# A change to a kernel

A Trainium2 kernel in raw Bass. Each change is traced through the code before it is run; then its result is given, and at the end why.

## The inputs

The reference program's inputs, by name, type and shape:

~~~text
x: float32 [4, 1024, 256]
ctx_1024: float32 [4, 77, 256]
mask_BxS2_bk0: bool [4, 77]
L0_attn_wq: float32 [1024, 256]
L0_attn_wk: float32 [1024, 256]
L0_attn_wv: float32 [1024, 256]
L0_attn_wo: float32 [256, 1024]
L0_xattn_Wq: float32 [256, 256]
L0_xattn_bq: float32 [256]
L0_xattn_Wkv: float32 [256, 512]
L0_xattn_bkv: float32 [512]
L0_xattn_Wo: float32 [256, 256]
L0_xattn_bo: float32 [256]
L0_ffn_w_red: float32 [256, 16]
L0_ffn_wg: float32 [8, 16]
L0_ffn_W1: float32 [8, 256, 512]
L0_ffn_b1: float32 [8, 512]
L0_ffn_W2: float32 [8, 512, 256]
L0_ffn_b2: float32 [8, 256]
L1_attn_W_qkv: float32 [256, 192]
L1_attn_b_qkv: float32 [192]
L1_attn_W_out: float32 [64, 256]
L1_attn_b_out: float32 [256]
L1_xattn_in_proj_weight: float32 [256, 768]
L1_xattn_in_proj_bias: float32 [768]
L1_xattn_out_proj_weight: float32 [256, 256]
L1_xattn_out_proj_bias: float32 [256]
L1_ffn_w_r: float32 [256, 1]
L1_ffn_b_r: float32 [1]
L1_ffn_W1: float32 [256, 1024]
L1_ffn_b1: float32 [1024]
L1_ffn_W2: float32 [1024, 256]
L1_ffn_b2: float32 [256]
~~~

## The kernel

This version passes the check below. Parts that the changes do not touch are left out, as marked.

~~~python
from contextlib import ExitStack
import concourse.bass as bass
from concourse import mybir
F32 = mybir.dt.float32
F32R = mybir.dt.float32r
BF16 = mybir.dt.bfloat16
I32 = mybir.dt.int32
ALU = mybir.AluOpType
ACT = mybir.ActivationFunctionType
AX = mybir.AxisListType
P = 128
D = 256
# ... lines 13 to 15 left out
        self.sems = sems
# ... lines 17 to 20 left out
    def inc(self, name, n=1):
        self.count[name] = self.count.get(name, 0) + n
    def at(self, name, back=0):
        value = self.count.get(name, 0) - back
        if self.reg is not None and self.per.get(name, 0):
            assert value > 0 or self.mute, name
            return self.reg * self.per[name] + value
        return value
# ... lines 29 to 40 left out
class Writer(Tally):
    def __init__(self, nc, eng, role, sems, weights=0):
        super().__init__(sems)
        self.nc, self.eng, self.role = nc, eng, role
        self.weights = weights
    def on(self, role):
        return self.role == role and not self.mute
    def wait(self, name, value):
        if isinstance(value, int) and value <= 0:
            return
        self.eng.wait_ge(self.sems[name], value)
# ... lines 52 to 59 left out
    def link(self, ins, name):
        if ins is not None:
            ins.then_inc(self.sems[name], 1)
        self.inc(name)
        if ins is not None:
            self.wait(name, self.at(name))
class Room:
    def __init__(self, nc, ctx, tag):
        self.nc, self.ctx, self.tag = nc, ctx, tag
        self.sems = []
# ... lines 70 to 73 left out
    def sb(self, name, shape, dt=F32):
        return self.ctx.enter_context(self.nc.sbuf_tensor(f"{self.tag}_{name}", shape, dt))
    def ps(self, name, shape, dt=F32):
        return self.ctx.enter_context(self.nc.psum_tensor(f"{self.tag}_{name}", shape, dt))
    def sem(self, name):
        self.sems.append(self.nc.alloc_semaphore(name=f"{self.tag}_{name}"))
        return self.sems[-1]
class Choice(Room):
    def __init__(self, nc, ctx, X, B, w_r, b_r, W1, b1, W2, b2):
        super().__init__(nc, ctx, "h")
        NT = X.shape[1]
        self.X, self.B, self.TB = X, B, NT // B
        self.S = S = self.TB * P
        self.KEEP = S // 2
        self.w_r, self.b_r, self.W1, self.b1, self.W2, self.b2 = w_r, b_r, W1, b1, W2, b2
        TB, H = self.TB, W1.shape[1]
        self.onesb = self.sb("onesb", [P, P], BF16)
        self.trib = self.sb("trib", [P, P], BF16)
        self.place = self.sb("place", [P, TB], I32)
# ... lines 93 to 106 left out
        self.before = self.sb("before", [P, TB + 1])
# ... lines 108 to 112 left out
        self.at = self.sb("at", [P, NT], I32)
# ... lines 114 to 120 left out
    def constants(self, eng):
# ... lines 122 to 124 left out
        eng.iota(self.place[:, :], [[P, self.TB]], base=0, channel_multiplier=1).then_inc(self.s["cst"], 1)
        eng.wait_ge(self.s["cst"], 4)
        eng.affine_select(out=self.trib[:, :], in_=self.trib[:, :], compare_op=ALU.is_ge, fill=0.0, base=-1,
                          pattern=[[1, P]], channel_multiplier=-1).then_inc(self.s["cst"], 1)
        eng.tensor_copy(self.li[:, :], self.place[:, :]).then_inc(self.s["cst"], 1)
# ... lines 130 to 136 left out
    def weigh(self, w, b, k):
# ... lines 138 to 140 left out
        if w.on("vector"):
# ... lines 142 to 144 left out
            w.eng.tensor_tensor(self.prod[:, :, :], self.X[:, t:t + 2, :], self.wrow[:, :].unsqueeze(1).to_broadcast([P, 2, D]),
                                ALU.mult).then_inc(self.s["pr"], 1)
            w.eng.wait_ge(self.s["pr"], n + 1)
# ... lines 148 to 173 left out
    def choose(self, w, b):
        TB = self.TB
        cols = slice(b * TB, (b + 1) * TB)
        if w.on("vector"):
# ... lines 178 to 183 left out
            w.eng.tensor_scalar(self.f[:, cols], self.sel[:, cols], -1.0, 2.0, ALU.mult, ALU.add).then_inc(self.s["sel"], 1)
    def rank(self, w, b, ps):
        TB = self.TB
        w.eng.wait_ge(self.s["selb"], b + 1)
        w.eng.matmul(ps[:, 0:TB + 1], self.trib[:, :], self.selb[:, b, :], start=True, stop=False)
        for t in range(TB):
            last = w.eng.matmul(ps[:, t + 1:TB + 1], self.onesb[:, :], self.selb[:, b, t:t + 1].to_broadcast([P, TB - t]),
                                start=False, stop=t == TB - 1)
        return last
    def places(self, w, b):
        TB, k = self.TB, 5 * b
        cols = slice(b * TB, (b + 1) * TB)
        if w.on("vector"):
            w.eng.scalar_tensor_tensor(out=self.u[:, :], in0=self.li[:, :], scalar=self.before[:, TB:TB + 1],
                                       in1=self.before[:, 0:TB], op0=ALU.add, op1=ALU.subtract).then_inc(self.s["pd"], 1)
            w.eng.wait_ge(self.s["pd"], k + 1)
            w.eng.tensor_tensor(self.d0[:, :], self.before[:, 0:TB], self.u[:, :], ALU.subtract).then_inc(self.s["pd"], 1)
            w.eng.wait_ge(self.s["pd"], k + 2)
            w.eng.tensor_tensor(self.d1[:, :], self.d0[:, :], self.sel[:, cols], ALU.mult).then_inc(self.s["pd"], 1)
# ... lines 203 to 205 left out
            w.eng.tensor_copy(self.at[:, cols], self.dest[:, :]).then_inc(self.s["at"], 1)
# ... lines 207 to 227 left out
def layer0_self_attention(nc, x, wqT, wkT, wvT, woT, y):
    TOK = x.shape[0]
    HD = 64
    SEG = wqT.shape[1] // HD
    ROWS = SEG * HD
    GH = 4
    GT = GH * HD
    NG = TOK // GT
    KC = ROWS // P
    SCALE = HD ** -0.5
    RING = 4
    XB = 3
    with ExitStack() as ctx:
# ... lines 241 to 253 stand in the diff
        qB = m.sb("qB", [P, 2, ROWS], F32R)
        kA = m.sb("kA", [P, 2, ROWS], F32R)
        kB = m.sb("kB", [P, 2, ROWS], F32R)
        vd = m.sb("vd", [P, 2, KC, HD])
# ... lines 258 to 264 stand in the diff
        rec = m.sb("rec", [P, 512])
        inv = m.sb("inv", [P, 512 // 32])
        oT = m.sb("oT", [P, 2, KC, P])
        res = m.sb("res", [P, 2, D])
        bst = m.sb("bst", [P, 2, 6])
        mv = m.sb("mv", [P, 2, 2])
        rstd = m.sb("rstd", [P, 2, 4])
        zero = m.sb("zero", [P, 1])
        mhalf = m.sb("mhalf", [P, 1])
        eps = m.sb("eps", [P, 1])
        idle = m.sb("idle", [1, 1])
        psS = m.ps("psS", [P, 2, 2, 512])
# ... lines 277 to 297 stand in the diff
                row, slot = w.fixed(g % NG * GT), w.fixed(g % XB)
                w.waits(("var", w.at("var")), ("mi", w.at("mi")))
                w.eng.dma_start(xg[:, bass.ds(slot, 1), :, :],
                                x[bass.ds(row, GT), :].rearrange("(t p) c -> p t c", p=P)).then_inc(sems["x"], 16)
                w.eng.dma_start(xs[:, :, :], x[bass.ds(row, GT), :].rearrange("(t p) c -> p t c", p=P))\
# ... lines 303 to 312 stand in the diff
                w.wait("md", w.at("md", back[0]))
                w.wait("ma", w.at("ma", back[1]))
                if kind == "T":
                    w.wait("x", w.at("x"))
                    for cc in range(2):
                        for tt in range(2):
                            last = w.eng.transpose(ps[:, (2 * cc + tt) * P:(2 * cc + tt + 1) * P],
                                                   xs[:, tt, cc * P:(cc + 1) * P], ident[:, :])
                elif kind in "QK":
                    wt = wq if kind == "Q" else wk
                    c = what[1]
                    if what == ("Q", 0) or what == ("K", 0):
                        w.wait("w" + kind.lower(), 16)
                    for cc in range(2):
                        last = w.eng.matmul(ps[:, 0:GT], wt[:, cc, c * P:(c + 1) * P], xT[:, cc, :],
# ... lines 328 to 338 stand in the diff
                        last = w.eng.matmul(ps[q * HD:(q + 1) * HD, :], ones[:, :], total[:, buf, q * 512:(q + 1) * 512],
                                            start=True, stop=True)
                elif kind == "O":
                    w.wait("w", 16)
                    w.wait("ot", w.at("ot"))
                    for c in range(KC):
                        last = w.eng.matmul(ps[:, 0:D], oT[:, buf, c, :], wo[:, c, :], start=c == 0, stop=c == KC - 1)
                last.then_inc(sems["mi"], 1)
            w.inc("mi")
# ... lines 348 to 354 stand in the diff
                src = ps[:, 0:GT].rearrange("p (h t) -> p h t", t=HD)
                def dst(t):
# ... lines 357 to 369 stand in the diff
            elif kind == "V":
                _, tt, c2 = what
                if w.on("scalar"):
                    w.wait("bv", w.at("bv"))
                    w.wait("mi", w.at("mi"))
                    w.eng.activation(vg[:, tt, c2 * 512:(c2 + 1) * 512], ps[:, :], ACT.Copy).then_inc(sems["ma"], 1)
            elif kind == "S":
                if w.on("vector"):
                    w.wait("mi", w.at("mi"))
                    w.eng.transpose(turned[:, :], ps[:, :]).then_inc(sems["md"], 1)
            elif kind == "O":
                if w.on("vector"):
                    w.wait("mi", w.at("mi"))
                    w.wait("yo", w.at("yo"))
                    xr = xg[:, bass.ds(G % XB, 1), buf, :].rearrange("p a c -> p (a c)")
                    w.eng.tensor_tensor(res[:, buf, :], ps[:, 0:D], xr, ALU.add).then_inc(sems["md"], 1)
                    w.wait("md", w.at("md", -1))
                if w.on("vector"):
                    w.link(w.eng.bn_stats(bst[:, buf, :], res[:, buf, :]), "dv")
                    w.eng.memset(idle[:, :], 0.0)
                    w.eng.bn_aggr(mv[:, buf, :], bst[:, buf, :]).then_inc(sems["var"], 1)
# ... lines 391 to 393 left out
            w.inc("ma" if kind in "TV" else "md")
        def root(w, buf):
            if w.on("gpsimd"):
                w.wait("y", w.at("y"))
                w.wait("var", w.at("var"))
                w.link(w.eng.tensor_tensor(rstd[:, buf, 0:1], mv[:, buf, 1:2], eps[:, :], ALU.add), "pl")
                w.link(w.eng.tensor_tensor(rstd[:, buf, 1:2], rstd[:, buf, 0:1], mhalf[:, :], ALU.pow), "pl")
                w.link(w.eng.tensor_tensor(rstd[:, buf, 2:3], mv[:, buf, 0:1], rstd[:, buf, 1:2], ALU.mult), "pl")
                w.eng.tensor_tensor(rstd[:, buf, 3:4], zero[:, :], rstd[:, buf, 2:3], ALU.subtract).then_inc(sems["rstd"], 1)
# ... lines 403 to 405 left out
        def norm_out(w, G, buf):
            if w.on("scalar"):
                w.wait("rstd", w.at("rstd"))
                w.eng.activation(res[:, buf, :], res[:, buf, :], ACT.Identity, bias=rstd[:, buf, 3:4],
                                 scale=rstd[:, buf, 1:2]).then_inc(sems["y"], 1)
            w.inc("y")
            if w.on("sync"):
                row = w.fixed(G * GT + buf * P)
                w.waits(("y", w.at("y")))
                w.eng.dma_start(y[bass.ds(row, P), :], res[:, buf, :]).then_inc(sems["yo"], 16)
            w.inc("yo", 16)
        def build(w, gbuf, j, b):
            if w.on("sync"):
                gbuf = w.fixed(gbuf)
                w.waits(("md", w.at("md")), ("s", w.at("s")))
                for t, rows, src, n in ((qA, 0, qhi, "a"), (kA, 0, khi, "a"), (qA, HD, qhi, "a"), (kA, HD, klo, "a"),
                                        (kB, HD, khi, "b"), (qB, HD, qlo, "b")):
                    for par in range(2):
                        w.eng.dma_start(t[rows:rows + HD, b, par * 512:(par + 1) * 512].bitcast(F32),
                                        src[par * HD:(par + 1) * HD, bass.ds(gbuf, 1), j, :].bitcast(F32)).then_inc(sems[f"{n}{b}"], 16)
            w.inc(f"a{b}", 8 * 16)
            w.inc(f"b{b}", 4 * 16)
        def build_v(w, j, b):
            if w.on("sync"):
                w.waits(("ma", w.at("ma")), ("pv", w.at("pv", 1)))
                tt, half = j // 2, j % 2
                for c2 in range(2):
                    w.eng.dma_start(vd[c2 * HD:(c2 + 1) * HD, b, :, :],
                                    vg[half * HD:(half + 1) * HD, tt, c2 * 512:(c2 + 1) * 512]
                                    .rearrange("p (k d) -> p k d", d=HD)).then_inc(sems["bv"], 16)
            w.inc("bv", 2 * 16)
        def largest(w, i, b, back=(0, 0)):
            u, half = i // 2, i % 2
# ... lines 439 to 445 stand in the diff
                w.wait("mxr", w.at("mxr", 1))
                w.eng.matmul(psX[:, half, :], qA[:, b, u * P:(u + 1) * P], kA[:, b, half * 512:(half + 1) * 512],
                             start=True, stop=True).then_inc(sems["mx"], 1)
            w.inc("mx")
            if w.on("vector"):
                w.wait("mx", w.at("mx"))
                w.eng.tensor_reduce(nmax[:, half, u:u + 1], psX[:, half, :], AX.X, ALU.max, negate=True)\
                    .then_inc(sems["mxr"], 1)
            w.inc("mxr")
        def max_rows(w, b):
            if w.on("tensor"):
                w.wait("mxr", w.at("mxr"))
                for half in range(2):
                    last = w.eng.transpose(psX[0:KC, 0, half * P:(half + 1) * P], nmax[:, half, :], ident[:, :])
                last.then_inc(sems["mt"], 1)
# ... lines 461 to 473 stand in the diff
            if w.on("tensor"):
                if a == 0:
                    if kc == 0:
                        w.wait(f"b{b}", w.at(f"b{b}"))
                    w.wait("e", w.at("e", 1))
                elif kc == 0:
                    w.wait("mb", w.at("mb"))
                kt, qt = (kB, qB) if a else (kA, qA)
                for q in range(2):
                    last = w.eng.matmul(psS[:, half, q, :], kt[:, b, kc * P:(kc + 1) * P], qt[:, b, q * 512:(q + 1) * 512],
                                        start=a == 0, stop=a == 1)
                if a:
                    last.then_inc(sems["s"], 1)
# ... lines 487 to 490 left out
            if w.on("scalar"):
                w.wait("s", w.at("s"))
                w.wait("pv", w.at("pv", {0: 3, 1: 2}.get(kc, 1 - kc % 2)))
                w.wait("ad", w.at("ad", 3 if kc in (0, 5, 6, 7) else 2))
                w.eng.activation(pr[:, n, :], psS[:, half, :, :].rearrange("p a b -> p (a b)"), ACT.Exp, scale=SCALE)\
                    .then_inc(sems["e"], 1)
            w.inc("e")
        def add_up(w, kc, buf):
            if kc == 0:
                return
            n = (w.count["e"] - 1) % RING
            if w.on("gpsimd"):
                w.wait("e", w.at("e"))
                if kc == 1:
# ... lines 505 to 507 left out
                first = pr[:, (n - 1) % RING, :] if kc == 1 else total[:, buf, :]
                w.eng.tensor_tensor(total[:, buf, :], first, pr[:, n, :], ALU.add).then_inc(sems["ad"], 1)
            w.inc("ad")
        def values(w, kc, b):
            n = w.count.get("pv", 0) % RING
            if w.on("tensor"):
                if kc == 0:
                    w.wait("bv", w.at("bv"))
                    w.wait("nm", w.at("nm"))
                w.wait("e", w.at("pv", -1))
                for q in range(2):
                    last = w.eng.matmul(psO[q * HD:(q + 1) * HD, :], vd[:, b, kc, :], pr[:, n, q * 512:(q + 1) * 512],
                                        start=kc == 0, stop=kc == KC - 1)
                last.then_inc(sems["pv"], 1)
            w.inc("pv")
        def take_out(w):
            if w.on("scalar"):
                w.wait("pv", w.at("pv"))
                w.wait("ot", w.at("ot"))
                w.eng.activation(oU[:, :], psO[:, :], ACT.Copy).then_inc(sems["nm"], 1)
            w.inc("nm")
        def turn_back(w):
            if w.on("vector"):
                w.wait("md", w.at("md"))
                w.wait("ot", w.at("ot"))
                w.link(w.eng.reciprocal(inv[:, :], turned[:, 0:512:32]), "dv")
                w.eng.transpose(rec[:, :], inv[:, :].unsqueeze(2).to_broadcast([P, 16, 32])).then_inc(sems["rec"], 1)
# ... lines 535 to 537 left out
        def divide(w, j):
            if w.on("gpsimd"):
                w.wait("nm", w.at("nm"))
                w.wait("rec", w.at("rec"))
                w.eng.tensor_tensor(oT[:, j // 2, :, (j % 2) * HD:(j % 2 + 1) * HD],
                                    oU[:, :].rearrange("p (c t) -> p c t", t=HD),
                                    rec[:, :].rearrange("p (c t) -> p c t", t=HD), ALU.mult).then_inc(sems["ot"], 1)
            w.inc("ot")
        def group(w, G, first=False, last=False):
            for j in range(GH):
                more = not (last and j == GH - 1)
                b, nb = j % 2, (j + 1) % 2
                old = not (first and j == 0)
                def step(i):
                    if more:
                        before = SLOTS.get(((j - 1) % GH, "3d")) if i == 0 else None
                        largest(w, i, nb, back=(int(before is not None and before[0] in "QK"), int(before == ("T",))))
                def piece(where, bank=None, under=(0, 0)):
                    task = SLOTS.get((j, where))
# ... lines 557 to 568 stand in the diff
                    for kc in (2 * p, 2 * p + 1):
                        scores(w, kc, b, 0)
                        step(2 * kc)
                        scores(w, kc, b, 1)
                        add_up(w, kc, j % 2)
                        if kc == 2 and j % 2 == 1 and not (first and j == 1):
                            norm_out(w, G - (j == 1), 1 if j == 1 else 0)
# ... lines 576 to 581 stand in the diff
                            divide(w, (j - 1) % GH)
                    if p == 1:
                        piece("1")
                    if p in (1, 2):
                        values(w, 2 * p - 2, b)
                        values(w, 2 * p - 1, b)
                        if p == 1 and old:
                            misc(w, ("S",), G, (j + 1) % 2)
# ... lines 590 to 596 stand in the diff
                if more:
# ... lines 598 to 603 stand in the diff
                    root(w, 1 if j == 0 else 0)
                if j == 1 and not last:
                    load_x(w, G + 2)
        def walk(w):
            banks = [psS[:, i // 2, i % 2, :] for i in range(4)] + [psX[:, i, :] for i in range(2)] + [psM[:, :]]
            load_x(w, 0)
# ... lines 610 to 629 stand in the diff
            misc(w, ("S",), NG - 1, 1, more=False)
            turn_back(w)
            divide(w, GH - 1)
            misc(w, ("O",), NG - 1, 1)
            root(w, 1)
            norm_out(w, NG - 1, 1)
            return w
        @block.sync
        def _(eng):
            w = walk(Writer(nc, eng, "sync", sems, weights=16))
            w.wait("yo", w.at("yo"))
        @block.gpsimd
        def _(eng):
            make_identity(eng, ident, sems["cst"])
            eng.memset(mhalf[:, :], -0.5).then_inc(sems["cst"], 1)
            eng.memset(eps[:, :], EPS).then_inc(sems["cst"], 1)
            eng.memset(zero[:, :], 0.0).then_inc(sems["cst"], 1)
            eng.memset(rowmask[:, :, :], 0.0).then_inc(sems["cst"], 1)
            eng.wait_ge(sems["cst"], 6)
            eng.affine_select(out=rowmask[:, :, :], in_=rowmask[:, :, :], compare_op=ALU.not_equal, fill=1.0, base=0,
                              pattern=[[-1, KC], [0, P]], channel_multiplier=1).then_inc(sems["cst"], 1)
            eng.wait_ge(sems["cst"], 7)
            walk(Writer(nc, eng, "gpsimd", sems))
        @block.vector
        def _(eng):
            eng.memset(ones[:, :], 1.0).then_inc(sems["cstv"], 1)
            eng.memset(qB[0:HD, :, :].bitcast(F32), 0.0).then_inc(sems["cstv"], 1)
            eng.memset(kB[0:HD, :, :].bitcast(F32), 0.0).then_inc(sems["cstv"], 1)
            eng.wait_ge(sems["cstv"], 3)
            eng.memset(kB[0:KC, :, :].bitcast(F32), 1.0).then_inc(sems["cstv"], 1)
            eng.wait_ge(sems["cst"], 7)
# ... lines 661 to 671 stand in the diff
            eng.wait_ge(sems["cst"], 2)
            eng.wait_ge(sems["cstv"], 4)
            walk(Writer(nc, eng, "tensor", sems))
def cross_attention(nc, tag, X, y, kv, w_q, b_q, w_k, b_k, w_v, b_v, w_o, b_o, mask, hall=None):
    B, TK, _ = kv.shape
    NT = X.shape[1]
    H, HD, R, NQ = 16, 16, 32, 4
    BT = 512
    NB = NT * P // BT
    BB = NB // B
    SCALE = HD ** -0.5
    FAR = -1e30
    RB = 3
    NS = 16 * (4 if mask is not None else 3)
    K4 = NQ * TK
    with ExitStack() as ctx:
        m = Room(nc, ctx, tag)
        wq, wk = (m.sb(n, [P, 2, NQ * P]) for n in ("wq", "wk"))
        wv, wo = (m.sb(n, [P, 2, D]) for n in ("wv", "wo"))
        bq, bk = (m.sb(n, [P, NQ]) for n in ("bq", "bk"))
        bqs, bks = (m.sb(n, [P, NQ]) for n in ("bqs", "bks"))
        bv = m.sb("bv", [P, D])
# ... lines 694 to 700 left out
        mb = m.sb("mb", [TK, B])
# ... lines 702 to 704 left out
        xT = m.sb("xT", [P, 2, BT])
# ... lines 706 to 708 left out
        nT = m.sb("nT", [H, BT])
        E = m.sb("E", [TK, 2, NQ, BT])
# ... lines 711 to 723 left out
        psS = m.ps("psS", [P, NQ, 512])
        psO = m.ps("psO", [P, 512])
        psM = m.ps("psM", [P, RB, 512])
        names = ("cst", "cstv", "x", "cx", "wk", "wq", "wv", "wo", "mi", "m0", "m1", "m2", "k", "kf", "kb", "qr", "qm", "s",
                 "ex", "pv", "tk", "dv", "ot", "xb", "var", "pl", "rstd", "y")
        sems = {n: m.sem(n) for n in names}
        block = ctx.enter_context(nc.Block())
        came = {}
        def bank(w):
            return w.count.get("mi", 0) % RB
        def turn_context(w, cc):
            k = bank(w)
            if w.on("tensor"):
                w.wait(f"m{k}", w.at(f"m{k}"))
                w.wait("cx", 16)
                for b in range(B):
                    last = w.eng.transpose(psM[:, k, b * TK:(b + 1) * TK], cx[:, b, cc * P:(cc + 1) * P], ident[0:TK, 0:TK])
                last.then_inc(sems["mi"], 1)
            w.inc("mi")
            if w.on("scalar"):
                w.wait("mi", w.at("mi"))
                w.eng.activation(cxT[:, cc, :], psM[:, k, 0:B * TK], ACT.Copy).then_inc(sems[f"m{k}"], 1)
            w.inc(f"m{k}")
            came["cx", cc] = (f"m{k}", w.at(f"m{k}"))
        def turn_mask(w):
# ... lines 749 to 753 left out
                last.then_inc(sems["mi"], 1)
            w.inc("mi")
            if w.on("vector"):
                w.wait("mi", w.at("mi"))
                w.eng.tensor_copy(mb[:, :], psM[0:TK, k, 0:B * P:P]).then_inc(sems[f"m{k}"], 1)
            w.inc(f"m{k}")
            came["mask"] = (f"m{k}", w.at(f"m{k}"))
        def keys(w):
            if w.on("tensor"):
                w.wait("wk", NS)
# ... lines 764 to 790 left out
        def context_values(w, half):
            k = bank(w)
            if w.on("tensor"):
                w.wait("wv", 32)
# ... lines 795 to 800 left out
                last.then_inc(sems["mi"], 1)
            w.inc("mi")
            if w.on("vector"):
                w.wait("wv", 32)
# ... lines 805 to 820 left out
                last.then_inc(sems["mi"], 1)
# ... lines 822 to 828 left out
        def queries(w, n, c):
            k = bank(w)
            if w.on("tensor"):
                w.wait("wq", 16)
# ... lines 833 to 837 left out
                last.then_inc(sems["mi"], 1)
# ... lines 839 to 857 left out
                             kblk[:, c, b, :, :].rearrange("p i k -> p (i k)"), start=True, stop=True).then_inc(sems["mi"], 1)
# ... lines 859 to 865 left out
        def turn_max(w, n):
# ... lines 867 to 872 left out
                last.then_inc(sems["mi"], 1)
            w.inc("mi")
            if w.on("scalar"):
                w.wait("mi", w.at("mi"))
                w.wait("qm", w.at("qm"))
                w.eng.activation(nT[:, :], psM[0:H, k, :], ACT.Copy).then_inc(sems[f"m{k}"], 1)
            w.inc(f"m{k}")
            if w.on("sync"):
                w.wait(f"m{k}", w.at(f"m{k}"))
                for c in range(NQ):
                    w.eng.dma_start(qF[0:P:R, n % 3, c, :], nT[4 * c:4 * c + 4, :]).then_inc(sems["qm"], 16)
            w.inc("qm", 16 * NQ)
        def scores(w, n, c):
# ... lines 886 to 897 left out
            if w.on("scalar"):
                w.wait("s", w.at("s"))
                w.wait("pv", seq - 1)
                out, src = (t.rearrange("p a b -> p (a b)") for t in (E[:, seq % 2, :, :], psS[0:TK, :, :]))
                if mask is not None:
                    if seq == 0:
                        w.wait(*came["mask"])
                    w.eng.activation(out, src, ACT.Exp, bias=mb[:, b:b + 1]).then_inc(sems["ex"], 1)
                else:
                    w.eng.activation(out, src, ACT.Exp).then_inc(sems["ex"], 1)
# ... lines 908 to 945 left out
        def outputs(w, n, half):
# ... lines 947 to 957 left out
                last.then_inc(sems["mi"], 1)
# ... lines 959 to 975 left out
            if w.on("gpsimd"):
# ... lines 977 to 982 left out
                w.eng.tensor_tensor(rstd[:, half, 3, :], zero[:, :], rstd[:, half, 2, :], ALU.subtract).then_inc(sems["rstd"], 1)
# ... lines 984 to 993 left out
        def rank(w, b):
            k = bank(w)
            if w.on("tensor"):
                w.wait(f"m{k}", w.at(f"m{k}"))
                hall.rank(w, b, psM[:, k, :]).then_inc(sems["mi"], 1)
            w.inc("mi")
            if w.on("vector"):
                w.wait("mi", w.at("mi"))
                w.eng.tensor_copy(hall.before[:, :], psM[:, k, 0:hall.TB + 1]).then_inc(sems[f"m{k}"], 1)
# ... lines 1003 to 1126 left out
        def _(eng):
            eng.dma_start(cx[:, :, :], kv.rearrange("b k c -> k b c")).then_inc(sems["cx"], 16)
            eng.dma_start(wk[:, :, :], w_k.rearrange("(a p) o -> p a o", p=P)).then_inc(sems["wk"], 16)
            if y is not None:
                eng.dma_start(X[:, 0:4, :], y.rearrange("(t p) c -> p t c", p=P)[:, 0:4, :]).then_inc(sems["x"], 16)
            eng.dma_start(wv[:, :, :], w_v.rearrange("(a p) o -> p a o", p=P)).then_inc(sems["wv"], 16)
            eng.dma_start(bv[:, :], b_v.partition_broadcast(P)).then_inc(sems["wv"], 16)
# ... lines 1134 to 1142 left out
            make_identity(eng, ident, sems["cst"])
            eng.memset(mhalf[:, :], -0.5).then_inc(sems["cst"], 1)
            eng.memset(eps[:, :], EPS).then_inc(sems["cst"], 1)
            eng.memset(zero[:, :], 0.0).then_inc(sems["cst"], 1)
            eng.memset(kblk[:, :, :, :, :].rearrange("p c b i k -> p (c b i k)").bitcast(F32), 0.0).then_inc(sems["cst"], 1)
            eng.wait_ge(sems["cst"], 6)
            walk(Writer(nc, eng, "gpsimd", sems))
        @block.vector
        def _(eng):
            eng.memset(vP[:, :, :, :], 0.0).then_inc(sems["cstv"], 1)
            eng.wait_ge(sems["cstv"], 1)
            eng.memset(vP[:, :, :, HD:HD + 1], 1.0).then_inc(sems["cstv"], 1)
            eng.wait_ge(sems["cst"], 2)
            eng.tensor_reduce(sel0[:, :], ident[:, 0::R], AX.X, ALU.add).then_inc(sems["cstv"], 1)
            eng.tensor_reduce(sel17[:, :], ident[:, HD + 1::R], AX.X, ALU.add).then_inc(sems["cstv"], 1)
            eng.wait_ge(sems["wk"], NS)
            if mask is not None:
                eng.tensor_scalar(mbias[:, :, :], mraw[:, :].bitcast(mybir.dt.uint8).rearrange("p (b k) -> p b k", k=TK), FAR, None,
                                  ALU.mult).then_inc(sems["cstv"], 1)
            else:
                eng.memset(mbias[:, :, :], 0.0).then_inc(sems["cstv"], 1)
            eng.tensor_scalar(bqs[:, :], bq[:, :], SCALE, None, ALU.mult).then_inc(sems["cstv"], 1)
            eng.wait_ge(sems["cstv"], 6)
            eng.tensor_tensor(bqs[:, :], bqs[:, :], sel17[:, :].to_broadcast([P, NQ]), ALU.add).then_inc(sems["cstv"], 1)
            eng.tensor_tensor(bks[:, :], bk[:, :], sel0[:, :].to_broadcast([P, NQ]), ALU.add).then_inc(sems["cstv"], 1)
            eng.wait_ge(sems["cstv"], 8)
            eng.wait_ge(sems["cst"], 6)
            walk(Writer(nc, eng, "vector", sems))
        @block.scalar
        def _(eng):
            for t, src in ((bk, b_k), (bq, b_q)):
                eng.dma_start(t[:, :], src).then_inc(sems["wk"], 16)
            if mask is not None:
                eng.dma_start(mraw[:, :], mask.partition_broadcast(P)).then_inc(sems["wk"], 16)
            eng.dma_start(wq[:, :, :], w_q.rearrange("(a p) o -> p a o", p=P)).then_inc(sems["wq"], 16)
# ... lines 1178 to 1180 left out
            eng.wait_ge(sems["cstv"], 8)
            walk(Writer(nc, eng, "scalar", sems))
        @block.tensor
        def _(eng):
            eng.wait_ge(sems["cst"], 6)
            eng.wait_ge(sems["cstv"], 8)
            walk(Writer(nc, eng, "tensor", sems))
GELU = ACT.Gelu
def sort_by_expert(nc, X, xT, w_red, wg, score, pos, rows, xs):
    NT = X.shape[1]
    E, G = wg.shape
# ... lines 1192 to 1194 left out
    with ExitStack() as ctx:
# ... lines 1196 to 1207 left out
        mx = m.sb("mx", [P, NT])
# ... lines 1209 to 1221 left out
        at = m.sb("at", [P, NT, E])
# ... lines 1223 to 1234 left out
        sems = {n: m.sem(n) for n in names}
# ... lines 1236 to 1246 left out
        def turn(w, k):
# ... lines 1248 to 1256 left out
            src = psT[:, k % 4, :].rearrange("p (c t) -> p c t", c=2)
            if w.on("scalar") and on_scalar(k):
                w.wait("tr", k + 1)
                w.eng.activation(dst, src, ACT.Copy).then_inc(sems["xa"], 1)
            if w.on("vector") and not on_scalar(k):
                w.wait("tr", k + 1)
                w.eng.tensor_copy(dst, src).then_inc(sems["xv"], 1)
        def shrink(w, s):
# ... lines 1265 to 1274 left out
            if w.on("scalar"):
                w.wait("r", s + 1)
                w.eng.activation(xr[:, s, :], psR[:, s, :], ACT.Copy).then_inc(sems["re"], 1)
# ... lines 1278 to 1291 left out
        def _(eng):
            eng.wait_ge(sems["wz"], 1)
            eng.dma_start(wr[:, :, 0:G], w_red.rearrange("(a p) g -> p a g", p=P)).then_inc(sems["w"], 16)
# ... lines 1295 to 1302 left out
            make_identity(eng, ident, sems["cst"])
            eng.memset(half[:, :], 0.5).then_inc(sems["cst"], 1)
            for e in range(E):
                eng.memset(first[:, e:e + 1], float(E - e)).then_inc(sems["cst"], 1)
            eng.wait_ge(sems["cst"], C_HALF + E)
            eng.wait_ge(sems["nv"], 2)
            eng.tensor_tensor(nrm[:, 1:2], nrm[:, 0:1], half[:, :], ALU.pow).then_inc(sems["np"], 1)
            eng.memset(ones[:, :], 1.0).then_inc(sems["cst"], 1)
            eng.memset(tri[:, :], 1.0).then_inc(sems["cst"], 1)
            eng.iota(ints[:, 0:NJ], [[1, NJ]], base=0, channel_multiplier=0).then_inc(sems["cst"], 1)
            eng.iota(ints[:, NJ:NJ + NT], [[P, NT]], base=0, channel_multiplier=0).then_inc(sems["cst"], 1)
            eng.iota(ints[:, NJ + NT:], [[0, 1]], base=0, channel_multiplier=1).then_inc(sems["cst"], 1)
            eng.wait_ge(sems["cst"], C_SCAN - 1)
            eng.affine_select(out=tri[:, :], in_=tri[:, :], compare_op=ALU.is_ge, fill=0.0, base=-1,
                              pattern=[[1, P]], channel_multiplier=-1).then_inc(sems["cst"], 1)
# ... lines 1318 to 1324 left out
        def _(eng):
            eng.preload_act_table(ACT.Exp)
            w = Writer(nc, eng, "scalar", sems)
            for k in range(PAIRS):
                turn(w, k)
                if k == PAIRS // 2:
                    w.wait("nt", 1)
                    eng.activation(wnT[:, :], psW[:, 0:E], ACT.Copy).then_inc(sems["nte"], 1)
# ... lines 1333 to 1338 left out
            eng.wait_ge(sems["cst"], C_IDENT)
# ... lines 1340 to 1355 left out
        def _(eng):
# ... lines 1357 to 1372 left out
            w.link(eng.tensor_copy(nums[:, :], ints[:, :]), "dv")
            w.wait("l", 8)
            logit = psT[:, :, 0:NT // 4 * E].rearrange("p q (t e) -> p q t e", e=E)
            w.link(eng.tensor_reduce(mx[:, :].rearrange("p (q t) -> p q t", q=4), logit, AX.X, ALU.max), "dv")
            eng.tensor_tensor(lg[:, :, :].rearrange("p (q t) e -> p q t e", q=4), logit,
                              spread(mx).rearrange("p (q t) e -> p q t e", q=4), ALU.subtract).then_inc(sems["lgd"], 1)
            w.wait("lgd", 1)
            w.link(eng.tensor_scalar(hit0[:, :, :], lg[:, :, :], 0.0, None, ALU.is_equal), "dv")
            w.link(eng.tensor_tensor(hit1[:, :, :], hit0[:, :, :], first[:, :].unsqueeze(1).to_broadcast([P, NT, E]), ALU.mult), "dv")
            w.link(eng.tensor_reduce(hm[:, :], hit1[:, :, :], AX.X, ALU.max), "dv")
            eng.tensor_tensor(hit[:, :, :], hit1[:, :, :], spread(hm), ALU.is_equal).then_inc(sems["hit"], 1)
            w.wait("ex", 1)
            w.link(eng.tensor_reduce(sm[:, :], ex[:, :, :], AX.X, ALU.add), "dv")
            w.link(eng.reciprocal(score[:, :], sm[:, :]), "dv")
            w.wait("mm", 1)
            w.link(eng.tensor_copy(tot[:, :, :].rearrange("p t e -> p (t e)"), psR[:, 0, 0:NT * E]), "dv")
            w.link(eng.tensor_copy(scan[:, 0, 0:1, :], tot[:, 0:1, :]), "dv")
            w.link(eng.tensor_tensor(scan[:, 0, 1:, :], tot[:, 1:, :], tot[:, 0:NT - 1, :], ALU.add), "dv")
            k, reach = 0, 2
            while reach < NT:
                eng.tensor_copy(scan[:, 1 - k, 0:reach, :], scan[:, k, 0:reach, :]).then_inc(sems["dv"], 1)
                w.inc("dv")
                w.link(eng.tensor_tensor(scan[:, 1 - k, reach:, :], scan[:, k, reach:, :], scan[:, k, 0:NT - reach, :], ALU.add), "dv")
# ... lines 1396 to 1398 left out
            w.link(eng.tensor_reduce(tiles[:, :], over[:, :, :], AX.X, ALU.add), "dv")
            w.link(eng.tensor_copy(ends[:, 0:1], tiles[:, 0:1]), "dv")
            for e in range(1, E):
                w.link(eng.tensor_tensor(ends[:, e:e + 1], ends[:, e - 1:e], tiles[:, e:e + 1], ALU.add), "dv")
            w.link(eng.tensor_tensor(base[:, :], ends[:, :], tiles[:, :], ALU.subtract), "dv")
            w.link(eng.tensor_scalar(base[:, :], base[:, :], float(P), None, ALU.mult), "dv")
            w.link(eng.tensor_tensor(at[:, :, :], scan[:, k, :, :], tot[:, :, :], ALU.subtract), "dv")
# ... lines 1406 to 1408 left out
            w.link(eng.tensor_tensor(at[:, :, :], at[:, :, :], base[:, :].unsqueeze(1).to_broadcast([P, NT, E]), ALU.add), "dv")
            w.link(eng.tensor_tensor(at[:, :, :], at[:, :, :], hit[:, :, :], ALU.mult), "dv")
            w.link(eng.tensor_reduce(posf[:, :], at[:, :, :], AX.X, ALU.add), "dv")
# ... lines 1412 to 1414 left out
            w.link(eng.tensor_reduce(rowf[:, :, 1], past[:, :, :], AX.X, ALU.add), "dv")
# ... lines 1416 to 1419 left out
def chosen_mlp(nc, X, hall, back, out):
    B, TB, S, KEEP = hall.B, hall.TB, hall.S, hall.KEEP
    H = hall.W1.shape[1]
# ... lines 1423 to 1425 left out
    with ExitStack() as ctx:
        m = Room(nc, ctx, "f")
        ident = m.sb("ident", [P, P])
        xT = m.sb("xT", [P, 2, B * KEEP])
# ... lines 1430 to 1463 left out
        def turn(w, b):
# ... lines 1465 to 1471 left out
            for cc in range(2):
                if w.on("scalar"):
                    w.wait("tr", b + 1)
                    w.eng.activation(xT[:, cc, b * KEEP:(b + 1) * KEEP], psT[:, cc, :], ACT.Copy).then_inc(sems["xt"], 1)
# ... lines 1476 to 1490 left out
        def down(w, b, i):
# ... lines 1492 to 1506 left out
            if w.on("sync"):
                w.wait("od", n + 1)
                w.eng.dma_start(back[b][i * P:(i + 1) * P, :], ob[:, b % 2, i, :]).then_inc(sems[f"st{b}"], 16)
# ... lines 1510 to 1517 left out
        def pick(w, b, t):
            n = b * TB + t
            if w.on("scalar"):
                w.eng.wait_ge(hall.s["sel"], 2 * b + 2)
                w.wait(f"g{t}", 16 * (b + 1))
                w.eng.activation(og[:, t, :], og[:, t, :], ACT.Copy, scale=hall.sel[:, n:n + 1]).then_inc(sems["pk"], 1)
        def add(w, b, k, pair):
            q = (2 * b + k) % 2
            first = b * TB + k * GR
            if w.on("vector"):
                w.wait("y", (2 * b + k - 1) * GR)
                w.wait(f"so{k}", 16 * b)
                for i in (2 * pair, 2 * pair + 1):
                    n = first + i
                    w.wait("pk", n + 1)
                    w.eng.scalar_tensor_tensor(out=res[:, q, i, :], in0=X[:, n, :], scalar=hall.f[:, n:n + 1],
                                               in1=og[:, k * GR + i, :], op0=ALU.mult, op1=ALU.add).then_inc(sems["sum"], 1)
# ... lines 1535 to 1688 left out
def layer1_self_attention(nc, X, xT, w_qkv, b_qkv, w_out, b_out, B):
    NT = X.shape[1]
    TB = NT // B
    S = TB * P
    HD = w_out.shape[0]
    KC = S // P
    SCALE = HD ** -0.5
    NW = 16 * 7
    with ExitStack() as ctx:
        m = Room(nc, ctx, "s")
        wq = m.sb("wq", [P, 2, HD])
# ... lines 1700 to 1705 left out
        rowmask = m.sb("rowmask", [16, KC, P])
# ... lines 1707 to 1709 left out
        pr = m.sb("pr", [P, 2, S])
# ... lines 1711 to 1727 left out
        psS = m.ps("psS", [P, 2, 2, 512])
        psO = m.ps("psO", [P, 2, 512])
        psX = m.ps("psX", [P, 2, 512])
# ... lines 1731 to 1735 left out
        def bank(w):
# ... lines 1737 to 2029 left out
        def _(eng):
            src = w_qkv.rearrange("(a p) o -> p a o", p=P)
# ... lines 2032 to 2075 left out
def expert_mlps(nc, xs, rows, W1, b1, W2, b2, os):
    E, _, H = W1.shape
    NJ = rows.shape[1]
    HC = H // P
    SLOTS = 4
# ... lines 2081 to 2083 left out
    with ExitStack() as ctx:
# ... lines 2085 to 2092 left out
        xT = m.sb("xT", [P, 2, 2, P])
# ... lines 2094 to 2225 left out
def add_experts(nc, X, xT, score, pos, os, hall):
    NT = X.shape[1]
    GR = 4
    NG = NT // GR
    with ExitStack() as ctx:
# ... lines 2231 to 2289 left out
        def turn(w, j):
            for h in range(2):
                bank = 2 * (j % 2) + h
# ... lines 2293 to 2302 left out
                src = psT[:, bank, :].rearrange("p (c t) -> p c t", c=2)
# ... lines 2304 to 2355 left out
def two_layers(nc, a, out):
    B, TK, _ = a["ctx"].shape
    TOK = a["x"].shape[0]
    NT = TOK // P
    E = a["L0_ffn_W1"].shape[0]
# ... lines 2361 to 2365 left out
    with nc.sbuf_tensor("X", [P, NT, D], F32) as X, nc.sbuf_tensor("score", [P, NT], F32) as score, \
            nc.sbuf_tensor("pos", [P, NT], I32) as pos, nc.sbuf_tensor("rows", [P, NJ, 2], I32) as rows:
        cross_attention(nc, "c0", X, y, a["ctx"], *[a["L0_xattn_" + n] for n in ("Wq", "bq", "Wk", "bk", "Wv", "bv", "Wo", "bo")],
                        a["mask"])
        with nc.sbuf_tensor("xT0", [P, 2, TOK], F32) as xT:
            sort_by_expert(nc, X, xT, a["L0_ffn_w_red"], a["L0_ffn_wg"], score, pos, rows, sorted_in)
        expert_mlps(nc, sorted_in, rows, *[a["L0_ffn_" + n] for n in ("W1", "b1", "W2", "b2")], sorted_out)
        with ExitStack() as ctx:
            hall = Choice(nc, ctx, X, B, *[a["L1_ffn_" + n] for n in ("w_r", "b_r", "W1", "b1", "W2", "b2")])
            with nc.sbuf_tensor("xT1", [P, 2, TOK], F32) as xT:
# ... lines 2376 to 2419 left out
~~~

## The check

Each version is built for the chip and then run in the instruction-level simulator with its race detector on. The run must end, and the outputs must be finite and agree with the reference within bounds. A version can fail by a data race, a semaphore race, a deadlock, NaN or inf, wrong values, a read of memory that it has not written, or a refusal by the build. The simulator fills memory that was never written with NaN and refuses most reads of bytes that still belong to an earlier tile. The race detector takes semaphore waits and drains, with what follows from them, as order. Queue order serves between TensorE's matmuls and transposes, except in the row-tile case below; on another engine it does not order a compute instruction's write after an earlier compute instruction's read, whatever the distance. It also counts as data races, when nothing orders them, two engines on one PSUM bank and 32-partition quadrant, reads included; two matmuls from different row tiles of one tiling mode into one bank and quadrant; and two Pool instructions in which different Q7 cores both read or both write the same 16 partitions, the cores being counted from each operand's start partition. A wait on an engine's compute instruction covers its earlier compute instructions. Most reads of SBUF or PSUM bytes last written under another tensor's name are refused, padding included.

## Change 1, to the kernel above

~~~diff
--- before.py
+++ after.py
@@ -241,13 +241,14 @@
         m = Room(nc, ctx, "a")
         wq = m.sb("wq", [P, 2, SEG * HD])
         wk = m.sb("wk", [P, 2, SEG * HD])
-        wv = m.sb("wv", [P, 2, SEG * HD])
+        wvh, wvl = (m.sb(n, [P, 2, SEG * HD], F32R) for n in ("wvh", "wvl"))
         wo = m.sb("wo", [P, KC, D])
         ident = m.sb("ident", [P, P])
         ones = m.sb("ones", [P, HD])
         xs = m.sb("xs", [P, 2, D])
         xg = m.sb("xg", [P, XB, 2, D])
         xT = m.sb("xT", [P, 2, GT])
+        xh, xl = (m.sb(n, [P, 2, GT], F32R) for n in ("xh", "xl"))
         qhi, qlo, khi, klo = (m.sb(n, [P, 2, GH, 512], F32R) for n in ("qhi", "qlo", "khi", "klo"))
         vg = m.sb("vg", [P, 2, 2 * 512])
         qA = m.sb("qA", [P, 2, ROWS], F32R)
@@ -258,7 +259,7 @@
         pr = m.sb("pr", [P, RING, ROWS])
         total = m.sb("total", [P, 2, ROWS])
         nmax = m.sb("nmax", [P, 2, KC])
-        nT = m.sb("nT", [KC, P])
+        nT = m.sb("nT", [KC, 2, P])
         rowmask = m.sb("rowmask", [KC, KC, P], mybir.dt.bfloat16)
         oU = m.sb("oU", [P, 512])
         turned = m.sb("turned", [P, 512])
@@ -277,21 +278,20 @@
         psX = m.ps("psX", [P, 2, 512])
         psO = m.ps("psO", [P, 512])
         psM = m.ps("psM", [P, 512])
-        names = ("cst", "cstv", "wq", "wk", "wv", "w", "x", "mi", "md", "ma", "ch", "a0", "a1", "b0", "b1", "bv", "mx", "mxr", "mt", "mb", "s", "e",
+        names = ("cst", "cstv", "wq", "wk", "wv", "w", "x", "mi", "md", "ma", "xl", "wh", "wl", "mn", "ch", "a0", "a1", "b0", "b1", "bv", "mx", "mxr", "mt", "mb", "s", "e",
                  "ad", "pv", "nm", "rec", "ot", "var", "pl", "rstd", "y", "yo", "dv")
         sems = {n: m.sem(n) for n in names}
         block = ctx.enter_context(nc.Block())
         def task_list():
-            qk = [("Q", c) for c in range(KC)] + [("K", c) for c in range(KC)]
-            places = [(0, "1"), (0, "2"), (0, "2b"), (0, "3b"), (0, "3c"), (0, "3d"),
-                      (1, "1"), (1, "2"), (1, "2b"), (1, "3"), (1, "3b"), (1, "3c"), (1, "3d"),
-                      (2, "1"), (2, "2"), (2, "2b")]
-            slots = dict(zip(places, qk, strict=True))
-            slots[0, "3"] = slots[2, "3"] = ("O",)
-            for n, place in enumerate(((2, "3b"), (2, "3c"), (3, "3"), (3, "3b"))):
+            slots = dict(zip(PLACES, QK, strict=True))
+            slots[0, "3"] = slots[2, "3b"] = ("O",)
+            slots[2, "3"] = ("T",)
+            for n, place in enumerate(((0, "k6"), (1, "k1"), (2, "k6"), (2, "k7"))):
                 slots[place] = ("V", n // 2, n % 2)
-            slots[3, "3d"] = ("T",)
             return slots
+        QK = [("Q", c) for c in range(KC)] + [("K", c) for c in range(KC)]
+        PLACES = [(3, "1"), (3, "3"), (3, "3b"), (3, "3c"), (3, "3d"), (0, "1"), (0, "3b"), (0, "3c"),
+                  (1, "1"), (1, "3"), (1, "3b"), (1, "3c"), (1, "3d"), (2, "1"), (2, "2"), (2, "2b")]
         SLOTS = task_list()
         def load_x(w, g):
             if w.on("sync"):
@@ -303,10 +303,11 @@
                     .then_inc(sems["x"], 16)
             w.inc("x", 32)
         def taken(w):
-            for b in range(2):
-                w.wait(f"a{b}", w.at(f"a{b}", 8 * 16))
-                w.wait(f"b{b}", w.at(f"b{b}", 4 * 16))
-        def misc(w, what, G, buf, more=True, bank=None, back=(0, 0)):
+            w.wait("a0", w.at("a0", 8 * 16))
+            w.wait("b0", w.at("b0", 4 * 16))
+            w.wait("a1", w.at("a1"))
+            w.wait("b1", w.at("b1"))
+        def misc(w, what, G, buf, more=True, bank=None, back=(0, 0), fresh=False):
             kind = what[0]
             ps = psM if bank is None else bank
             if w.on("tensor"):
@@ -328,11 +329,12 @@
                                             start=cc == 0, stop=cc == 1)
                 elif kind == "V":
                     _, tt, c2 = what
-                    if tt == 0 and c2 == 0:
-                        w.wait("wv", 16)
-                    for cc in range(2):
-                        last = w.eng.matmul(ps[:, :], xT[:, cc, tt * P:(tt + 1) * P],
-                                            wv[:, cc, c2 * 512:(c2 + 1) * 512], start=cc == 0, stop=cc == 1)
+                    w.wait("wl", 1)
+                    w.wait("xl", w.at("xl"))
+                    for n, (xp, wp) in enumerate(((xh, wvh), (xh, wvl), (xl, wvh))):
+                        for cc in range(2):
+                            last = w.eng.matmul(ps[:, :], xp[:, cc, tt * P:(tt + 1) * P], wp[:, cc, c2 * 512:(c2 + 1) * 512],
+                                                start=n == 0 and cc == 0, stop=n == 2 and cc == 1)
                 elif kind == "S":
                     w.wait("ad", w.at("ad", 3 if more else 0))
                     for q in range(2):
@@ -348,7 +350,15 @@
             if kind == "T":
                 if w.on("scalar"):
                     w.wait("mi", w.at("mi"))
+                    w.wait("xl", w.at("xl"))
                     w.eng.activation(xT[:, :, :].rearrange("p a b -> p (a b)"), ps[:, :], ACT.Copy).then_inc(sems["ma"], 1)
+                    w.eng.activation(xh[:, :, :].rearrange("p a b -> p (a b)"), ps[:, :], ACT.Copy).then_inc(sems["ma"], 1)
+                if w.on("vector"):
+                    w.wait("ma", w.at("ma", -2))
+                    w.eng.tensor_tensor(xl[:, :, :].rearrange("p a b -> p (a b)"), xT[:, :, :].rearrange("p a b -> p (a b)"),
+                                        xh[:, :, :].rearrange("p a b -> p (a b)").bitcast(F32), ALU.subtract).then_inc(sems["xl"], 1)
+                w.inc("xl")
+                w.inc("ma")
             elif kind in "QK":
                 hi, lo = (qhi, qlo) if kind == "Q" else (khi, klo)
                 c = what[1]
@@ -357,13 +367,13 @@
                     v = t[:, bass.ds(buf, 1), :, c * HD:(c + 1) * HD]
                     return v.rearrange("p b h t -> p (b h) t")
                 if w.on("scalar"):
-                    if what == ("Q", 0):
+                    if what == ("Q", 0) and not fresh:
                         taken(w)
                     w.wait("mi", w.at("mi"))
                     w.eng.activation(dst(hi), src, ACT.Copy).then_inc(sems["ch"], 1)
                 w.inc("ch")
                 if w.on("vector"):
-                    if what == ("Q", 0):
+                    if what == ("Q", 0) and not fresh:
                         taken(w)
                     w.wait("ch", w.at("ch"))
                     w.eng.tensor_tensor(dst(lo), src, dst(hi).bitcast(F32), ALU.subtract).then_inc(sems["md"], 1)
@@ -439,7 +449,7 @@
             if w.on("tensor"):
                 if i == 0:
                     w.wait(f"a{b}", w.at(f"a{b}"))
-                    w.wait("mb", w.at("mb"))
+                    w.wait("mn", w.at("mn"))
                 if i in (0, 13):
                     w.wait("md", w.at("md", back[0]))
                     w.wait("ma", w.at("ma", back[1]))
@@ -461,13 +471,15 @@
             w.inc("mt")
             if w.on("vector"):
                 w.wait("mt", w.at("mt"))
-                w.link(w.eng.tensor_copy(nT[:, :], psX[0:KC, 0, 0:P]), "dv")
-                w.link(w.eng.tensor_tensor(psX[0:KC, 0, 2 * P:3 * P], nT[:, :], psX[0:KC, 0, P:2 * P], ALU.min), "dv")
+                w.link(w.eng.tensor_copy(nT[:, 0, :], psX[0:KC, 0, 0:P]), "dv")
+                w.eng.tensor_tensor(nT[:, 1, :], nT[:, 0, :], psX[0:KC, 0, P:2 * P], ALU.min).then_inc(sems["mn"], 1)
+                w.wait("mn", w.at("mn", -1))
                 w.eng.tensor_tensor(qB[0:KC, b, :].rearrange("p (u q) -> p u q", q=P),
-                                    psX[0:KC, 0, 2 * P:3 * P].unsqueeze(1).to_broadcast([KC, KC, P]), rowmask[:, :, :], ALU.mult)\
+                                    nT[:, 1, :].unsqueeze(1).to_broadcast([KC, KC, P]), rowmask[:, :, :], ALU.mult)\
                     .then_inc(sems["mb"], 1)
             else:
-                w.inc("dv", 2)
+                w.inc("dv")
+            w.inc("mn")
             w.inc("mb")
         def scores(w, kc, b, a):
             half = kc % 2
@@ -557,12 +569,9 @@
                     if task is None or (last and task[0] != "O") or (not old and task[0] == "O"):
                         return under
                     if task[0] == "O":
-                        misc(w, task, G - (j == 0), 1 if j == 0 else 0)
+                        misc(w, task, G - (j == 0), 1 if j == 0 else 0, bank=bank, back=under)
                     else:
-                        if bank is not None and w.on("tensor"):
-                            w.wait("mxr", w.at("mxr"))
-                            w.wait("mb", w.at("mb"))
-                        ahead = 2 if task[0] == "T" else 1
+                        ahead = 2 if task[0] == "T" or j == 3 else 1
                         misc(w, task, G + ahead, (G + ahead) % 2, bank=bank, back=under)
                     return (under[0], under[1] + 1) if task[0] in "TV" else (under[0] + 1, under[1])
                 for p in range(KC // 2):
@@ -576,6 +585,7 @@
                         if kc == KC - 1 and not (last and j >= 2):
                             build(w, (G + (j + 2) // GH) % 2, (j + 2) % GH, b)
                         step(2 * kc + 1)
+                        piece(f"k{kc}")
                         if old and kc == 4:
                             turn_back(w)
                         if old and kc == 5:
@@ -590,7 +600,10 @@
                         if p == 1 and more:
                             build_v(w, (j + 1) % GH, nb)
                     if p == 2:
-                        piece("2b", bank=psX[:, 1, :], under=piece("2"))
+                        under = piece("2")
+                        if w.on("tensor") and (j, "2b") in SLOTS:
+                            w.wait("mxr", w.at("mxr"))
+                        piece("2b", bank=psX[:, 1, :], under=under)
                 for kc in range(KC - 4, KC):
                     values(w, kc, b)
                 take_out(w)
@@ -598,6 +611,8 @@
                     max_rows(w, nb)
                 first_d, first_a = under = piece("3")
                 under = piece("3b", bank=psX[:, 1, :], under=under)
+                if w.on("tensor") and (j, "3c") in SLOTS:
+                    w.wait("mn", w.at("mn"))
                 under = piece("3c", bank=psX[:, 0, :], under=under)
                 piece("3d", under=(under[0] - first_d, under[1] - first_a))
                 if j % 2 == 0 and old:
@@ -610,20 +625,29 @@
             misc(w, ("T",), 0, 0)
             load_x(w, 1)
             for i in range(2 * KC):
-                misc(w, ("QK"[i // KC], i % KC), 0, 0, bank=banks[i % 7], back=(min(i, 6), 0))
+                misc(w, ("QK"[i // KC], i % KC), 0, 0, bank=banks[i % 7], back=(min(i, 6), 0), fresh=True)
             build(w, 0, 0, 0)
             build(w, 0, 1, 1)
+            if w.on("vector"):
+                w.wait("wh", 1)
+                w.wait("wv", 16)
+                w.eng.tensor_tensor(wvl[:, :, :], pr[:, 0:2, :], wvh[:, :, :].bitcast(F32), ALU.subtract)\
+                    .then_inc(sems["wl"], 1)
             for tt in range(2):
                 for c2 in range(2):
                     misc(w, ("V", tt, c2), 0, 0, bank=banks[2 * tt + c2], back=(0, 2 * tt + c2))
             build_v(w, 0, 0)
+            misc(w, ("T",), 1, 1)
             if w.role == "tensor":
                 w.wait("md", w.at("md"))
                 w.wait("ma", w.at("ma"))
             for i in range(2 * KC):
                 largest(w, i, 0)
             max_rows(w, 0)
-            misc(w, ("T",), 1, 1)
+            for n, (i, task) in enumerate((i, t) for i, t in enumerate(QK) if PLACES[i][0] == 3):
+                misc(w, task, 1, 1, bank=psS[:, n // 2, n % 2, :] if n < 4 else psM[:, :], back=(min(n, 4), 0), fresh=True)
+            if w.role == "tensor":
+                w.wait("md", w.at("md"))
             group(w, 0, first=True)
             w.loop(w.eng, NG - 2, lambda i: group(w, i + 1))
             group(w, NG - 1, last=True)
@@ -661,11 +685,13 @@
             walk(Writer(nc, eng, "vector", sems))
         @block.scalar
         def _(eng):
-            for t, src, n in ((wq, wqT, "wq"), (wk, wkT, "wk"), (wv, wvT, "wv")):
-                eng.dma_start(t[:, :, :], src.rearrange("(a p) o -> p a o", p=P)).then_inc(sems[n], 16)
+            for t, src, n in ((wq, wqT, "wq"), (wk, wkT, "wk"), (pr[:, 0:2, :], wvT, "wv")):
+                eng.dma_start(t if n == "wv" else t[:, :, :], src.rearrange("(a p) o -> p a o", p=P)).then_inc(sems[n], 16)
             eng.dma_start(wo[:, :, :], woT.rearrange("(c p) e -> p c e", p=P)).then_inc(sems["w"], 16)
             eng.preload_act_table(ACT.Exp)
             eng.wait_ge(sems["cstv"], 4)
+            eng.wait_ge(sems["wv"], 16)
+            eng.activation(wvh[:, :, :], pr[:, 0:2, :], ACT.Copy).then_inc(sems["wh"], 1)
             walk(Writer(nc, eng, "scalar", sems))
         @block.tensor
         def _(eng):
~~~

### Trace

1. The hunks in order.
 - Tensors: `wv` becomes `wvh`, `wvl` (F32R); `xh`, `xl` are new; `nT` gains a middle dimension of 2.
 - Semaphores `xl`, `wh`, `wl`, `mn` are new.
 - Slots: Q/K tasks now start at j=3, `("T",)` moves to (2,"3"), the second `("O",)` to (2,"3b"), V tasks to k6, k1, k6, k7.
 - `taken`: full waits on a1/b1, waits one build back on a0/b0. `misc` gets `fresh`.
 - V is six F32R matmuls. T makes two scalar copies plus a vector subtract.
 - `largest` waits `mn`. `max_rows` keeps the minimum in SBUF.
 - `piece` passes a bank to O, drops the internal mxr/mb waits, and uses ahead 2 for j=3. Explicit mxr and mn waits precede 2b and 3c.
 - Prologue: split of Wv from staging in `pr`, T for group 1 earlier, five Q tasks for group 1.

2. Space. ROWS = 1024 and KC = 8. Bytes per partition: wq, wk, wvh, wvl 32768; wo 8192; ident and ones 768; xs and xg 8192; xT, xh, xl 6144; four q/k split tensors 65536; vg 8192; qA to kB 32768; vd 4096; pr 16384; total 8192; nmax 64; nT 1024; rowmask 2048; oU, turned, rec 6144; inv 64; oT 8192; res 2048; the small ones 112. The sum is 210928. The SBUF skill page gives about 208 KiB usable, 212992. About 2 KB remain, enough for padding of small tensors. Callers' lines 2361 to 2365 are left out, but `X` is opened after them. PSUM stays at 8 banks.

3. Slot table. `PLACES` has 5 + 3 + 5 + 3 = 16 entries, matching 16 QK tasks for `strict=True`. Both names are assigned before `task_list()` is called.

4. Does x data line up? In group G, T at (2,"3") turns G+2. Q tasks at j=3 use ahead 2, and those at j=0..2 of the next group use ahead 1, hence the same x. V at (0,k6), (1,k1), (2,k6), (2,k7) uses G+1, still present until (2,"3"). The prologue's T for group 1 fills this for group 0. `load_x(G+2)` comes at the end of j=1, after the earlier T through `mi`, and before the next T, which waits `x`.

5. xT/xh/xl overwrites. The scalar copies wait `mi` of the T transposes. These follow all K and V matmuls on TensorE, which complete in program order. `w.wait("xl", w.at("xl"))` covers the previous subtract's reads of xT and xh. The vector waits `w.at("ma", -2)`, and T increments `ma` exactly twice (the extra `w.inc("ma")` and the final one). V waits `xl`, which also covers xh. Closed on both sides.

6. `piece` still returns +1 for T although `ma` rose by 2. At (2,"3b") O has back (0,1), so it waits for the first of the two copies. Its bank is psX[:,1], not psM, so this is merely stricter than required. The tasks at 3c and 3d do not exist for j=2. `largest` for j=3, i=0 uses back (0,0). No shortfall.

7. Does Q0 at (3,"1") overwrite rows still being copied? It writes buffer (G+2)%2 = G%2. Builds at kc=7: j=0 head 2, j=1 head 3 (b=1), j=2 head 0 of G+1 from the other buffer. `taken` waits a1/b1 in full, hence j=1, and a0/b0 one build back, hence j=0. For group 0, a0 has 128 + 128 + 128 and the wait is 256. Can j=2's increments meet that value early? Build j=2 waits `s` of scores that TensorE issues after its full waits on a0 (in `largest`, i=0) and b0, so j=0's had landed. The next a1 increments, at j=3 kc=7, are issued after `md` including Q0, whose vector subtract follows both engines' waits. No semaphore race appears.

8. Is every chunk ready when head 0 of G+1 is built? The last K is at (2,"2b"), at the end of p=2, and the build comes at kc=7 with `md` full. It is.

9. vg reuse. build_v reads tt=0 at j=3 of the previous group and at j=0 p=1; V(0,*) comes at (0,k6) and (1,k1), after these. tt=1 is read at j=1 and j=2 p=1, and V(1,*) comes at k6 and k7 of j=2. The activation waits `bv` in full. The next read, j=3 p=1, waits `ma`.

10. Banks. V on psM waits md and ma in full, so k7 waits for k6's evacuation. 2b on psX[:,1] has the explicit mxr wait, and max_rows touches only bank 0. 3b follows max_rows' tensor wait on mxr. 3c on psX[:,0] waits `mn`; the last psX read is the min, and the qB multiply reads `nT[:, 1, :]`, not psX. 3d at j=1 and j=3: under (3,0) minus first_d 1 gives back 2, which covers the task at "3" on psM. Next head's i=0 uses back (1,0), leaving out only 3d on psM.

11. nT. The min has one PSUM and one SBUF input; the multiply has two SBUF inputs starting at partition 0. Does the next min overwrite nT[:,1] while the multiply still reads? Queue order is no help on VectorE. The multiply's `mb` is waited for by tensor in scores kc=0, a=0; later `mx` and `mt` from tensor are waited for by vector. Ordered. nT[:,0] is covered by the `mn` wait at -1. Both branches count one `dv`.

12. Staging in `pr`. The DMA signals `wv`; scalar and vector both wait 16. The subtract waits `wh` and signals `wl`; V waits `wl`. The first exp writes pr slot 0 after `s` from tensor, after V, after `wl`, so both reads of pr come first, including scalar's own read through `wh`. Scalar issues wvh before its walk, so vector's `wh` wait cannot hang.

13. Prologue banks. V n waits ma at count − n = 2, both T copies, with md full for psS. T on group 1 waits everything. Five Q tasks go to four psS banks and psM: `ma` is waited in full, covering V evacuations and T, while md back n concerns only their own fresh banks. A full md wait follows before scores. `fresh` skips `taken`; buffer 1 has had no reader.

14. Numerics: xh·wh + xh·wl + xl·wh drops only xl·wl, a tiny term. start is set on the first and stop on the sixth matmul. Operands are all F32R written by ScalarE or VectorE as F32R, like qhi and qlo.

15. Loop lines 29 to 40 are left out; the new `at` uses (`xl`, `mn`) have positive counts before the loop, and wl/wh are plain constants.

Weighing: no fault was found. The riskiest new access is Q0 at j=3 writing the current group's q/k buffer, closed by `w.wait("a1", w.at("a1"))` with its siblings. The remaining doubt is the tight SBUF total and the unseen loop helper. The forecast is a pass.

Verdict before the run: it passes the check (chance of passing: 83 in 100).

### Result

The version passed the check. It also gave the right result on a Trainium2 chip.

## Why change 1 passed

A near version failed with a data race:

~~~text
PsumBankConflict: PSUM bank conflict (core 0): Activation READ(a_psS) and the earlier PE WRITE(a_psS) both use PSUM bank 0, partitions 0-31, and nothing orders them: the earlier instruction is PE instruction #93 and engine Activation is only synchronized with PE instructions through #84.
Prior Instruction I-3186 :  PE Matmult wait:S[a_b0]>=64 out=[dt.float32@a_psS_set:[[2048, 128], [1, 512]]] in=[dt.float32r@a_qA_set:[[2048, 128], [1, 512]], dt.float32r@a_kA_set:[[2048, 128], [1, 128]]] start_tensor_calc=True stop_tensor_calc=False tile_size=(128, 128) tile_position=(0, 0) 
[cut]
~~~

From that version to this one:

~~~diff
--- before.py
+++ after.py
@@ -647,4 +647,6 @@
             for n, (i, task) in enumerate((i, t) for i, t in enumerate(QK) if PLACES[i][0] == 3):
                 misc(w, task, 1, 1, bank=psS[:, n // 2, n % 2, :] if n < 4 else psM[:, :], back=(min(n, 4), 0), fresh=True)
+            if w.role == "tensor":
+                w.wait("md", w.at("md"))
             group(w, 0, first=True)
             w.loop(w.eng, NG - 2, lambda i: group(w, i + 1))
~~~

The easiest place to break is the hand-over from the prologue to `group(w, 0, first=True)`. The change puts five Q tasks for group 1 there, four of them in `psS` banks through `psS[:, n // 2, n % 2, :] if n < 4`. ScalarE (`activation(dst(hi), src, ACT.Copy)`) and VectorE (the subtract) still read those banks.

The next TensorE writer is `scores` with kc=0, a=0. In the printed code it waits only for `b0` and for `e` one back, which is nothing yet; the `mb` wait sits in the a=1 branch. None of these follows the new copies.

The message fits: a PE matmul with `S[a_b0]>=64`, `a_qA` and `a_kA` writes bank 0, and Activation is synchronized only through PE #84, not #93. It does not name the reader; it is likely the first Q copy, since an exp waits for `s`.

The differing lines, `if w.role == "tensor":` with `w.wait("md", w.at("md"))`, hold TensorE until all five subtracts are done. Each subtract waits for `ch`, so the scalar reads are covered too. The rule of one engine per bank and quadrant is in the message and on the PSUM skill page.

The trace in hindsight. The forecast was right. Step 13 decided it, with "A full md wait follows before scores", though it did not show that kc=0, a=0 had no other wait, and the closing step ranked the q/k buffer as riskiest instead. Step 11 is false where it says "`mb` is waited for by tensor in scores kc=0, a=0": the `elif kc == 0` belongs to a=1. Its ordering still holds, since a=1 precedes the next `max_rows`. The sum 210928, the 16 places and the 384 against 256 on `a0` recount correctly. The result settles the doubts about the SBUF total and about the loop helper, whose lines are left out.

To carry over. When prologue work is moved into PSUM banks that the main loop writes first, check that the first matmul into each bank waits for the last reader on every engine, reading which branch each existing wait sits in.
